# A change to a kernel

A Trainium2 kernel in Tile for eight cores. Each change is traced through the code before it is run; then its result is given, and at the end why.

## The inputs

From the reference program:

~~~python
kernel_name = 'mk_macaron_d2_jaxref_r4_281ae0'
~~~

The reference program's inputs, by name, type and shape, before any split over the cores:

~~~text
L0_attn_x: bfloat16 [16, 512, 256]
L0_attn_Wqkv: bfloat16 [3, 768, 256]
L0_attn_bqkv: bfloat16 [3, 768]
L0_attn_Wout: bfloat16 [3, 256, 256]
L0_attn_bout: bfloat16 [3, 256]
L0_ffn_W_up: bfloat16 [1024, 256]
L0_ffn_W_down: bfloat16 [256, 1024]
L0_ffn_W_q: bfloat16 [512, 256]
L0_ffn_keys: bfloat16 [4, 64, 2, 64]
L0_ffn_down_embed: bfloat16 [1024, 256]
L0_ffn_up_embed: bfloat16 [1024, 256]
L1_attn_Wq: bfloat16 [256, 256]
L1_attn_Wk: bfloat16 [256, 256]
L1_attn_Wv: bfloat16 [256, 256]
L1_ffn_W_r: bfloat16 [256, 256]
L1_ffn_W_k: bfloat16 [256, 256]
L1_ffn_W_v: bfloat16 [256, 256]
L1_ffn_mu_r: bfloat16 [256]
L1_ffn_mu_k: bfloat16 [256]
~~~

## The kernel

This version passes the check below.

~~~python
import functools
from contextlib import ExitStack
import numpy as np
import ml_dtypes
from concourse import mybir
from concourse.replica_groups import get_cc_xor_peer_info
BF = mybir.dt.bfloat16
F32 = mybir.dt.float32
I32 = mybir.dt.int32
U16 = mybir.dt.uint16
ALU = mybir.AluOpType
AF = mybir.ActivationFunctionType
AX = mybir.AxisListType
GROUP = [list(range(8))]
EPS = 1e-5
OFFSET = 8.0
SPAN = 60.0
LAG = 2.0
WARM = 10
LIMIT = float((75.0 * 4 / 257) ** 2)
def input_shard_spec():
    return {"L0_attn_x": (("core_a", "core_b", "hbm"), None, None)}
def kernel(tc, ins, outs):
    nc = tc.nc
    V, S, G, T = nc.vector, nc.scalar, nc.gpsimd, nc.tensor
    bf = ml_dtypes.bfloat16
    with tc.sbuf_pool(name="const", bufs=1) as cp, tc.sbuf_pool(name="work", bufs=2) as wk, \
            tc.psum_pool(name="psum", bufs=1) as pp, ExitStack() as late, ExitStack() as early:
        stg = early.enter_context(tc.sbuf_pool(name="stage", bufs=3))
        ep = early.enter_context(tc.sbuf_pool(name="early", bufs=1))
        wf = early.enter_context(tc.sbuf_pool(name="workf", bufs=2))
        banks = {"f": 4, "a": 3, "o": 1}
        def mm(name="mm", tag="a"):
            return pp.tile([128, 512], F32, name=name, tag=tag, bufs=banks[tag])
        def mmb(name="mmb", tag="a"):
            return pp.tile([128, 1024], BF, name=name, tag=tag, bufs=banks[tag])
        def table(arr, name):
            return nc.inline_tensor(np.ascontiguousarray(arr), name=name)
        X, XH, xin = [[], []], [[], []], []
        def load_x(b):
            t = stg.tile([128, 4, 256], BF, name=f"xin{b}", tag="st2")
            nc.sync.dma_start(out=t[:], in_=ins["L0_attn_x"][b].rearrange("(t p) f -> p t f", p=128))
            xin.append(t)
            for hf in range(2):
                xh = cp.tile([128, 2, 256], F32, name=f"X{b}{hf}")
                XH[b].append(xh)
                for i in range(2):
                    X[b].append(xh[:, i, :])
                    S.copy(out=xh[:, i, :], in_=t[:, 2 * hf + i, :])
        load_x(0)
        p_ = np.arange(128)
        ident = cp.tile([128, 128], BF, name="ident")
        nc.sync.dma_start(out=ident[:], in_=table(np.eye(128).astype(bf), "c_ident")[:])
        code = np.zeros((128, 128), np.int32)
        code[:, :64] = np.minimum(np.arange(64), 16)
        code[:, 64:] = np.arange(64)
        codet = cp.tile([128, 128], I32, name="codet")
        nc.sync.dma_start(out=codet[:], in_=table(code, "c_code")[:])
        nhalf = cp.tile([128, 8], F32, name="nhalf")
        V.memset(nhalf[:], -0.5)
        ones = cp.tile([128, 128], BF, name="ones")
        V.memset(ones[:], 1.0)
        epst = cp.tile([128, 128], BF, name="epst")
        V.memset(epst[:], 1e-9)
        flip = [0, 0]
        def evac(out, in_, scale=None):
            flip[0] ^= flip[1]
            if not flip[0]:
                if scale is None:
                    S.copy(out=out, in_=in_)
                else:
                    S.mul(out=out, in_=in_, mul=scale)
            else:
                if scale is None:
                    V.tensor_copy(out=out, in_=in_)
                else:
                    V.tensor_scalar(out=out, in0=in_, scalar1=scale, scalar2=None, op0=ALU.mult)
        def load_nat(src, n, k, name):
            t = stg.tile([128, n // 128, k], BF, name=name, tag="stage" if n * k > 131072 else "st2")
            nc.sync.dma_start(out=t[:], in_=src.rearrange("(a p) k -> p a k", p=128))
            return t
        def wtile(n, k, name):
            return cp.tile([128, k // 128, n], BF, name=name)
        def load_T(src, n, k, name, scale=None, out=None):
            nat = load_nat(src, n, k, name + "_n")
            if out is None:
                out = stg.tile([128, k // 128, n], BF, name=name, tag="stage" if n * k > 131072 else "st2")
            flat = out[:].rearrange("p a b -> p (a b)")
            blocks = [(kc, nb) for kc in range(k // 128) for nb in range(n // 128)]
            for s in range(0, len(blocks), 8):
                grp = blocks[s:s + 8]
                ps = mmb("wT")
                for j, (kc, nb) in enumerate(grp):
                    T.transpose(ps[:, j * 128:(j + 1) * 128], nat[:, nb, kc * 128:(kc + 1) * 128], ident[:])
                evac(flat[:, s * 128:(s + len(grp)) * 128], ps[:, :len(grp) * 128], scale)
            return out
        dbufs, idxs, negms, hTs, vps = [], [], [], [], []
        rr = {"h": 0, "d": 0, "i": 0, "v": 0, "n": 0}
        def nxt(key, lst):
            t = lst[rr[key] % len(lst)]
            rr[key] += 1
            return t
        downT = wtile(1024, 256, "downT")
        WupT = wtile(1024, 256, "WupT")
        WdT = wtile(256, 1024, "WdT")
        upE = cp.tile([128, 16, 256], BF, name="upE")
        WoT = [wtile(256, 256, f"WoT{r}") for r in range(2)]
        crow = cp.tile([1, 256], BF, name="crow")
        WrkT = [cp.tile([128, 2, 2, 256], BF, name=f"W{w}mix") for w in range(2)]
        WvT4 = wtile(256, 256, "WvT4")
        AqT = wtile(256, 256, "AqT")
        AkT = wtile(256, 256, "AkT")
        AvT = wtile(256, 256, "AvT")
        def prep_upE():
            for r in range(2):
                nc.sync.dma_start(out=upE[64 * r:64 * r + 64], in_=ins["L0_ffn_up_embed"].rearrange("(a p) k -> p a k", p=64))
        def prep_wo():
            for r in range(2):
                load_T(ins["L0_attn_Wout"][r], 256, 256, f"WoT{r}_t", scale=third, out=WoT[r])
            bo = stg.tile([1, 2, 256], BF, name="bo", tag="bo", bufs=1)
            nc.sync.dma_start(out=bo[:], in_=ins["L0_attn_bout"][0:2].unsqueeze(0))
            ps = mm("crps")
            for r in range(2):
                for c in range(2):
                    T.matmul(ps[0:1, 0:256], lhsT=bq[:, r, 4 + c:5 + c], rhs=WoT[r][:, c, :], start=(r == 0 and c == 0), stop=(r == 1 and c == 1))
            crf = stg.tile([1, 256], F32, name="crf", tag="crf", bufs=1)
            V.tensor_add(out=crf[:], in0=bo[:, 0, :], in1=bo[:, 1, :])
            V.scalar_tensor_tensor(out=crow[:], in0=crf[:], scalar=third, in1=ps[0:1, 0:256], op0=ALU.mult, op1=ALU.add)
        def prep_rwkv():
            mu = stg.tile([128, 2, 2], BF, name="mu", tag="mu")
            muf = stg.tile([128, 2, 2, 2], F32, name="muf", tag="muf")
            with nc.allow_non_contiguous_dma(reason="mu columns"):
                nc.sync.dma_start(out=mu[:, 0, :], in_=ins["L1_ffn_mu_r"].rearrange("(a p) -> p a", p=128))
                nc.sync.dma_start(out=mu[:, 1, :], in_=ins["L1_ffn_mu_k"].rearrange("(a p) -> p a", p=128))
            V.tensor_copy(out=muf[:, :, 0, :], in_=mu[:])
            V.tensor_scalar(out=muf[:, :, 1, :], in0=mu[:], scalar1=-1.0, scalar2=1.0, op0=ALU.mult, op1=ALU.add)
            for w, nm in enumerate(("L1_ffn_W_r", "L1_ffn_W_k")):
                base = load_T(ins[nm], 256, 256, f"W{w}base")
                for s in range(2):
                    for c in range(2):
                        V.tensor_scalar(out=WrkT[w][:, s, c, :], in0=base[:, c, :], scalar1=muf[:, w, s, c:c + 1], scalar2=None, op0=ALU.mult)
            load_T(ins["L1_ffn_W_v"], 256, 256, "WvT4_t", scale=0.25, out=WvT4)
        def prep_l1w():
            load_T(ins["L1_attn_Wq"], 256, 256, "AqT_t", scale=1.0 / 16.0, out=AqT)
            load_T(ins["L1_attn_Wk"], 256, 256, "AkT_t", out=AkT)
            load_T(ins["L1_attn_Wv"], 256, 256, "AvT_t", out=AvT)
        PREP = {
            "downT": lambda: load_T(ins["L0_ffn_down_embed"], 1024, 256, "downT_t", out=downT),
            "WupT": lambda: load_T(ins["L0_ffn_W_up"], 1024, 256, "WupT_t", out=WupT),
            "WdT": lambda: load_T(ins["L0_ffn_W_down"], 256, 1024, "WdT_t", out=WdT),
            "upE": prep_upE, "WoT": prep_wo, "rwkv": prep_rwkv, "l1w": prep_l1w,
        }
        ready = set()
        def need(name):
            if name not in ready:
                ready.add(name)
                PREP[name]()
        def layernorm(xs, out, tag, split=False):
            n = len(xs)
            st = wk.tile([128, 4, 6], F32, name="bnst")
            mv = wk.tile([128, 4, 2], F32, name="bnmv", bufs=4)
            for i in range(n):
                V.bn_stats(out=st[:, i, :], in_=xs[i])
                V.bn_aggr(out=mv[:, i, :], in_=st[:, i, :])
            rs = wk.tile([128, 4], F32, name="rstd", bufs=4)
            G.tensor_scalar(out=rs[:, 0:n], in0=mv[:, 0:n, 1], scalar1=EPS, scalar2=None, op0=ALU.add)
            G.tensor_tensor(out=rs[:, 0:n], in0=rs[:, 0:n], in1=nhalf[:, 0:n], op=ALU.pow)
            nb = wk.tile([128, 4], F32, name="nb", bufs=4)
            V.scalar_tensor_tensor(out=nb[:, 0:n], in0=mv[:, 0:n, 0], scalar=-1.0, in1=rs[:, 0:n], op0=ALU.mult, op1=ALU.mult)
            h = wk.tile([128, n, 256], BF, name=f"hln{n}")
            ps = mmb("hps", tag)
            psv = ps[:, 0:256 * n].rearrange("p (c t) -> p c t", c=2)
            for i in range(n):
                if split and i % 2:
                    V.tensor_scalar(out=h[:, i, :], in0=xs[i], scalar1=mv[:, i, 0:1], scalar2=rs[:, i:i + 1], op0=ALU.subtract, op1=ALU.mult)
                else:
                    S.activation(out=h[:, i, :], in_=xs[i], func=AF.Identity, scale=rs[:, i:i + 1], bias=nb[:, i:i + 1])
                for c in range(2):
                    T.transpose(psv[:, c, i * 128:(i + 1) * 128], h[:, i, c * 128:(c + 1) * 128], ident[:])
            V.tensor_copy(out=out, in_=psv)
        def layernorm_into(b, hf, hT, tag):
            layernorm(X[b][2 * hf:2 * hf + 2], hT[:, :, 2 + 256 * hf:258 + 256 * hf], tag, split=True)
        def layernorm_half(b, hf, tag):
            hT = wf.tile([128, 2, 256], BF, name="hTh", bufs=5)
            layernorm(X[b][2 * hf:2 * hf + 2], hT[:], tag)
            return hT
        def ffn_top(b, hf):
            hT = layernorm_half(b, hf, "f")
            yield 1.5
            def hs(c, i):
                return hT[:, c, i * 128:(i + 1) * 128]
            tops4 = wf.tile([128, 2, 4, 8], F32, name="tops4", bufs=4)
            for i in range(2):
                ps = mm("sim", "f")
                for c in range(2):
                    T.matmul(ps[:], lhsT=hs(c, i), rhs=Wsim[:, c, :], start=(c == 0), stop=(c == 1))
                sime = wf.tile([128, 4, 128], F32, name="sime")
                V.scalar_tensor_tensor(out=sime[:].bitcast(I32), in0=ps[:].rearrange("p (h k) -> p h k", h=4).bitcast(I32), scalar=-64,
                                       in1=codet[:].unsqueeze(1).to_broadcast([128, 4, 128]), op0=ALU.bitwise_and, op1=ALU.bitwise_or)
                top = wf.tile([128, 4, 2, 8], F32, name="top")
                for h in range(4):
                    for p in range(2):
                        V.max(out=top[:, h, p, :], in_=sime[:, h, p * 64:(p + 1) * 64])
                sums = wf.tile([128, 4, 8, 8], F32, name="sums")
                G.tensor_tensor(out=sums[:], in0=top[:, :, 0, :].unsqueeze(3).to_broadcast([128, 4, 8, 8]),
                                in1=top[:, :, 1, :].unsqueeze(2).to_broadcast([128, 4, 8, 8]), op=ALU.add)
                exy = wf.tile([128, 4, 2, 8], I32, name="exy")
                V.tensor_scalar(out=exy[:, :, 0, :], in0=top[:, :, 0, :].bitcast(I32), scalar1=63, scalar2=6, op0=ALU.bitwise_and, op1=ALU.logical_shift_left)
                V.tensor_scalar(out=exy[:, :, 1, :], in0=top[:, :, 1, :].bitcast(I32), scalar1=63, scalar2=None, op0=ALU.bitwise_and)
                ecand = wf.tile([128, 4, 8, 8], I32, name="ecand")
                G.tensor_tensor(out=ecand[:], in0=exy[:, :, 0, :].unsqueeze(3).to_broadcast([128, 4, 8, 8]),
                                in1=exy[:, :, 1, :].unsqueeze(2).to_broadcast([128, 4, 8, 8]), op=ALU.add)
                comb = sums[:].rearrange("p h i j -> p h (i j)")
                V.scalar_tensor_tensor(out=comb.bitcast(I32), in0=comb.bitcast(I32), scalar=-2048,
                                       in1=ecand[:].rearrange("p h i j -> p h (i j)"), op0=ALU.bitwise_and, op1=ALU.bitwise_or)
                for h in range(4):
                    V.max(out=tops4[:, i, h, :], in_=comb[:, h, :])
                yield 3.0
            return hT, tops4
        def ffn_rest(b, hf, hT, tops4):
            def hs(c, i):
                return hT[:, c, i * 128:(i + 1) * 128]
            t16 = tops4[:].rearrange("p i h k -> p (i h) k")
            z = wf.tile([128, 8, 8], F32, name="zz", bufs=2)
            V.tensor_tensor(out=z[:], in0=t16, in1=t16[:, :, 0:1].to_broadcast([128, 8, 8]), op=ALU.subtract)
            pe = wf.tile([128, 8, 8], F32, name="pexp", bufs=4)
            S.activation(out=pe[:], in_=z[:], func=AF.Exp)
            sm = wf.tile([128, 8], F32, name="psm")
            V.tensor_reduce(out=sm[:], in_=pe[:], axis=AX.X, op=ALU.add)
            rc = wf.tile([128, 8], F32, name="prc")
            V.reciprocal(out=rc[:], in_=sm[:])
            prob = wf.tile([128, 8, 8], F32, name="prob", bufs=4)
            G.tensor_tensor(out=prob[:], in0=pe[:], in1=rc[:].unsqueeze(2).to_broadcast([128, 8, 8]), op=ALU.mult)
            ei = wf.tile([128, 2, 32], I32, name="ei", bufs=2)
            V.tensor_scalar(out=ei[:], in0=tops4[:].rearrange("p i h k -> p i (h k)").bitcast(I32), scalar1=2047, scalar2=None, op0=ALU.bitwise_and)
            idx = nxt("i", idxs)
            em = wf.tile([128, 2, 32], I32, name="em", bufs=2)
            V.tensor_scalar(out=em[:], in0=ei[:], scalar1=1023, scalar2=None, op0=ALU.min)
            V.tensor_copy(out=idx[:, :, 0:32], in_=em[:])
            lohi = wf.tile([128, 2, 2, 32], I32, name="lohi", bufs=2)
            V.tensor_scalar(out=lohi[:, 0], in0=em[:], scalar1=63, scalar2=None, op0=ALU.bitwise_and)
            V.tensor_scalar(out=lohi[:, 1], in0=em[:], scalar1=6, scalar2=None, op0=ALU.logical_shift_right)
            lhb = wf.tile([128, 3, 2, 32], BF, name="lhb", bufs=4)
            V.tensor_copy(out=lhb[:, 0:2], in_=lohi[:])
            yield 1.0
            need("downT")
            dsel = wf.tile([128, 2, 32], F32, name="dsel", bufs=2)
            for i in range(2):
                db = nxt("d", dbufs)
                for n in range(2):
                    ps = mm("dps", "f")
                    for c in range(2):
                        T.matmul(ps[:], lhsT=hs(c, i), rhs=downT[:, c, n * 512:(n + 1) * 512], start=(c == 0), stop=(c == 1))
                    S.copy(out=db[:, 512 * n:512 * n + 512], in_=ps[:])
                if i % 2 == 0:
                    g = wf.tile([128, 2, 516], BF, name="gat")
                G.indirect_copy(g[:, i % 2, :], db[:], idx[:, i, :], i_know_this_is_slow=True)
                if i % 2:
                    gm = g[:, :, 0:512].rearrange("p i (a b) -> p i a b", b=16)
                    V.tensor_tensor(out=gm, in0=gm, in1=m16[:].unsqueeze(1).unsqueeze(1).to_broadcast([128, 2, 32, 16]), op=ALU.mult)
                    for w in (8, 4, 2):
                        V.tensor_tensor(out=gm[:, :, :, 0:w], in0=gm[:, :, :, 0:w], in1=gm[:, :, :, w:2 * w], op=ALU.add)
                    V.tensor_tensor(out=dsel[:, i - 1:i + 1, :], in0=gm[:, :, :, 0], in1=gm[:, :, :, 1], op=ALU.add)
                yield 1.5
            need("WupT")
            hid = wf.tile([128, 8, 256], BF, name="hid", bufs=4)
            for n in range(0, 8, 2):
                ps = mm("ups", "f")
                for j in range(2):
                    for c in range(2):
                        T.matmul(ps[:, j * 256:(j + 1) * 256], lhsT=WupT[:, c, (n + j) * 128:(n + j + 1) * 128], rhs=hT[:, c, :], start=(c == 0), stop=(c == 1))
                th = wf.tile([128, 512], BF, name="hth", bufs=2)
                S.activation(out=th[:], in_=ps[:], func=AF.Tanh, scale=0.5)
                V.scalar_tensor_tensor(out=hid[:, n:n + 2, :].rearrange("p n t -> p (n t)"), in0=th[:], scalar=1.0, in1=ps[:], op0=ALU.add, op1=ALU.mult)
                yield 0.5
            u = wf.tile([128, 2, 32], F32, name="uu", bufs=2)
            V.tensor_tensor(out=u[:], in0=prob[:].rearrange("p (i h) k -> p i (h k)", i=2), in1=dsel[:], op=ALU.mult)
            uth = wf.tile([128, 2, 32], F32, name="uth", bufs=2)
            S.activation(out=uth[:], in_=u[:], func=AF.Tanh, scale=0.5)
            V.scalar_tensor_tensor(out=lhb[:, 2], in0=uth[:], scalar=1.0, in1=u[:], op0=ALU.add, op1=ALU.mult)
            lhT = wf.tile([128, 3, 2, 32], BF, name="lhT", bufs=4)
            V.transpose(out=lhT[:].rearrange("p a i g -> p (a i g)"), in_=lhb[:].rearrange("p a i g -> p (a i g)"))
            need("upE")
            need("WdT")
            yield 0.5
            for i in range(2):
                y = mm("yps", "f")
                for c in range(8):
                    T.matmul(y[:, 0:256], lhsT=hid[:, c, i * 128:(i + 1) * 128], rhs=WdT[:, c, :], start=(c == 0), stop=False, skip_group_check=True)
                pr = wf.tile([128, 2, 32, 2], BF, name="pr")
                V.tensor_copy(out=pr[:], in_=lhT[:, 0:2, i, :].unsqueeze(3).to_broadcast([128, 2, 32, 2]))
                oB = wf.tile([128, 32, 64], BF, name="oB")
                V.tensor_tensor(out=oB[:].rearrange("p g (e t) -> p g e t", t=2), in0=pr[:, 0].unsqueeze(2).to_broadcast([128, 32, 32, 2]),
                                in1=io128[:, 0:64].rearrange("p (e t) -> p e t", t=2).unsqueeze(1).to_broadcast([128, 32, 32, 2]), op=ALU.is_equal)
                oA = wf.tile([128, 32, 16], BF, name="oA")
                V.tensor_tensor(out=oA[:].rearrange("p g (e t) -> p g e t", t=2), in0=pr[:, 1].unsqueeze(2).to_broadcast([128, 32, 8, 2]),
                                in1=io128[:, 0:16].rearrange("p (e t) -> p e t", t=2).unsqueeze(1).to_broadcast([128, 32, 8, 2]), op=ALU.is_equal)
                oW = wf.tile([128, 32, 16], BF, name="oW")
                G.tensor_tensor(out=oW[:], in0=lhT[:, 2, i, :].unsqueeze(2).to_broadcast([128, 32, 16]), in1=oA[:], op=ALU.mult)
                wt = wf.tile([128, 16, 64], BF, name="wt")
                sa = [mm("sps0", "f"), mm("sps1", "f")]
                for g_ in range(32):
                    for q in range(4):
                        qs = slice(32 * q, 32 * q + 32)
                        r = q // 2
                        T.matmul(sa[q % 2][64 * r:64 * r + 64, g_ * 16:(g_ + 1) * 16], lhsT=oB[qs, g_, :], rhs=oW[qs, g_, :], start=True, stop=True)
                for q in range(2):
                    S.copy(out=wt[:, :, 32 * q:32 * q + 32].rearrange("p c g -> p g c"), in_=sa[q][:].rearrange("p (g c) -> p g c", g=32))
                for c in range(16):
                    for r in range(2):
                        rs_ = slice(64 * r, 64 * r + 64)
                        T.matmul(y[rs_, 0:256], lhsT=wt[rs_, c, :], rhs=upE[rs_, c, :], start=False, stop=(c == 15), skip_group_check=True)
                V.scalar_tensor_tensor(out=X[b][2 * hf + i], in0=y[:, 0:256], scalar=0.25, in1=X[b][2 * hf + i], op0=ALU.mult, op1=ALU.add)
                yield 4.0
        def dilated(b, hf, guard):
            hT = layernorm_half(b, hf, "a")
            yield 1.5
            oT, pend = [], []
            def pv_part(at, vp, g, box):
                if g == 0:
                    box.append(mm("ops", "o"))
                for c in range(2):
                    for o in range(2):
                        hd = 8 * c + 2 * g + o
                        T.matmul(box[0][:, hd * 17:(hd + 1) * 17], lhsT=at[:, 2 * c + o, :], rhs=vp[:, hd, :], start=True, stop=True)
                if g == 3:
                    ov = box[0][:, 0:272].rearrange("p (h d) -> p h d", h=16)
                    rc = wf.tile([128, 16], F32, name="orc")
                    V.reciprocal(out=rc[:], in_=ov[:, :, 16])
                    on = wf.tile([128, 256], BF, name="on")
                    V.tensor_tensor(out=on[:].rearrange("p (h d) -> p h d", h=16), in0=ov[:, :, 0:16], in1=rc[:].unsqueeze(2).to_broadcast([128, 16, 16]), op=ALU.mult)
                    box[0] = on
            def norm_part(box, ot, sl):
                on = box[0]
                otp = mmb("otp")
                for c in range(2):
                    T.transpose(otp[:, c * 128:(c + 1) * 128], on[:, c * 128:(c + 1) * 128], ident[:])
                V.tensor_copy(out=ot[:, :, sl], in_=otp[:, 0:256].rearrange("p (c q) -> p c q", c=2))
            for r in range(2):
                qm = wf.tile([128, 2, 2, 256], BF, name="qm", bufs=3)
                kk = wf.tile([128, 2, 256], BF, name="kk", bufs=3)
                ps = mm("qps")
                for c in range(2):
                    for k in range(2):
                        T.matmul(ps[:, c * 256:(c + 1) * 256], lhsT=WqkvT[r][:, k, c * 128:(c + 1) * 128], rhs=hT[:, k, :], start=(k == 0), stop=(k == 1))
                for c in range(2):
                    S.activation(out=qm[:, c, 0, :], in_=ps[:, c * 256:(c + 1) * 256], func=AF.Identity, scale=fcolt[:, 0:1], bias=bqm[:, r, c, 0:1])
                    V.tensor_scalar(out=qm[:, c, 1, :], in0=ps[:, c * 256:(c + 1) * 256], scalar1=fcolt[:, 1:2], scalar2=bqm[:, r, c, 1:2], op0=ALU.mult, op1=ALU.add)
                ps = mm("kps")
                for c in range(2):
                    for k in range(2):
                        T.matmul(ps[:, c * 256:(c + 1) * 256], lhsT=WqkvT[r][:, k, 256 + c * 128:256 + (c + 1) * 128], rhs=hT[:, k, :], start=(k == 0), stop=(k == 1))
                for c in range(2):
                    S.activation(out=kk[:, c, :], in_=ps[:, c * 256:(c + 1) * 256], func=AF.Identity, bias=bkv[:, r, c:c + 1])
                yield 1.5
                ot = wf.tile([128, 2, 256], BF, name=f"oT{r}", bufs=3)
                oT.append(ot)
                for s in range(2):
                    sl = slice(s * 128, (s + 1) * 128) if r == 0 else slice(s, s + 255, 2)
                    vps_ = mm("vps")
                    for k in range(2):
                        T.matmul(vps_[:, 0:256], lhsT=hT[:, k, sl], rhs=WqkvT[r][:, k, 512:768], start=(k == 0), stop=(k == 1))
                    vp = nxt("v", vps)
                    S.copy(out=vp[:, :, 0:16], in_=vps_[:, 0:256].rearrange("p (h d) -> p h d", h=16))
                    bd = None
                    if guard:
                        nm = nxt("n", negms)
                        for g in range(4):
                            sp = mm("sps1")
                            for c in range(2):
                                for o in range(2):
                                    T.matmul(sp[:, (2 * c + o) * 128:(2 * c + o + 1) * 128], lhsT=qm[32 * g:32 * g + 32, c, o, sl], rhs=kk[32 * g:32 * g + 32, c, sl], start=True, stop=True)
                            V.tensor_reduce(out=nm[:, g, 0:4], in_=sp[:].rearrange("p (j k) -> p j k", j=4), axis=AX.X, op=ALU.max, negate=True)
                        nps = mmb("nps")
                        T.transpose(nps[:, 0:128], nm[:].rearrange("p g j -> p (g j)"), ident[:])
                        bd = wf.tile([128, 4, 128], BF, name="bd", bufs=2)
                        V.tensor_tensor(out=bd[:], in0=nps[:, 0:128].unsqueeze(1).to_broadcast([128, 4, 128]), in1=m4[:], op=ALU.mult)
                    box = []
                    for g in range(4):
                        sp = mm("sps2")
                        gs = slice(32 * g, 32 * g + 32)
                        if guard:
                            T.matmul(sp[:], lhsT=ones[gs, :], rhs=bd[gs].rearrange("p j q -> p (j q)"), start=True, stop=False, skip_group_check=True)
                        for c in range(2):
                            T.matmul(sp[:, c * 256:(c + 1) * 256], lhsT=kk[gs, c, sl], rhs=qm[gs, c, :, sl], start=not guard, stop=True, skip_group_check=True)
                        at = wf.tile([128, 4, 128], BF, name="at", bufs=4)
                        S.activation(out=at[:].rearrange("p j q -> p (j q)"), in_=sp[:], func=AF.Exp)
                        pend.append(functools.partial(pv_part, at, vp, g, box))
                        if g == 3:
                            pend.append(functools.partial(norm_part, box, ot, sl))
                        while len(pend) > 2:
                            pend.pop(0)()
                        yield 0.65
            while pend:
                pend.pop(0)()
            yield 0.5
            need("WoT")
            for i in range(2):
                y = mm("ayps")
                T.matmul(y[:, 0:256], lhsT=ones[0:1, :], rhs=crow[:], start=True, stop=False)
                for r in range(2):
                    for c in range(2):
                        T.matmul(y[:, 0:256], lhsT=oT[r][:, c, i * 128:(i + 1) * 128], rhs=WoT[r][:, c, :], start=False, stop=(r == 1 and c == 1))
                V.tensor_tensor(out=X[b][2 * hf + i], in0=y[:, 0:256], in1=X[b][2 * hf + i], op=ALU.add)
                yield 0.5
        def rwkv(b, hf, hT, tag, final=None):
            need("rwkv")
            t0 = 2 + 256 * hf
            ka = wk.tile([128, 2, 256], BF, name="ka")
            ps = mm("rk", tag)
            for d in range(2):
                for s in range(2):
                    for c in range(2):
                        T.matmul(ps[:, d * 256:(d + 1) * 256], lhsT=WrkT[1][:, s, c, d * 128:(d + 1) * 128], rhs=hT[:, c, t0 - s:t0 - s + 256], start=(s + c == 0), stop=(s + c == 2))
            rl = wk.tile([128, 512], BF, name="rl")
            S.activation(out=rl[:], in_=ps[:], func=AF.Relu)
            V.tensor_tensor(out=ka[:].rearrange("p d t -> p (d t)"), in0=rl[:], in1=rl[:], op=ALU.mult)
            yield 1.0
            ps = mm("rr", tag)
            for i in range(2):
                for s in range(2):
                    for c in range(2):
                        T.matmul(ps[:, i * 256:(i + 1) * 256], lhsT=hT[:, c, t0 - s + i * 128:t0 - s + (i + 1) * 128], rhs=WrkT[0][:, s, c, :], start=(s + c == 0), stop=(s + c == 2))
            th = wk.tile([128, 512], BF, name="th")
            S.activation(out=th[:], in_=ps[:], func=AF.Tanh, scale=0.5)
            pv = mm("rv", tag)
            for i in range(2):
                for d in range(2):
                    T.matmul(pv[:, i * 256:(i + 1) * 256], lhsT=ka[:, d, i * 128:(i + 1) * 128], rhs=WvT4[:, d, :], start=(d == 0), stop=(d == 1))
            tt = wk.tile([128, 512], F32, name="tt", bufs=1)
            V.scalar_tensor_tensor(out=tt[:], in0=th[:], scalar=1.0, in1=pv[:], op0=ALU.add, op1=ALU.mult)
            out = XH[b][hf] if final is None else final[:, 4 * b + 2 * hf:4 * b + 2 * hf + 2, :]
            V.tensor_tensor(out=out[:].rearrange("p i f -> p (i f)"), in0=XH[b][hf][:].rearrange("p i f -> p (i f)"), in1=tt[:], op=ALU.add)
            yield 1.5
        BLK = [(j, j) for j in range(4)] + [(0, 1), (0, 2), (0, 3), (2, 3), (1, 2), (1, 3)]
        BIDX = {v: k for k, v in enumerate(BLK)}
        def l1_proj(b, hf, hT, q, kr, v, tag):
            layernorm_into(b, hf, hT, tag)
            yield 1.5
            need("l1w")
            t0 = 2 + 256 * hf
            ps = mm("l1qp", tag)
            for d in range(2):
                for c in range(2):
                    T.matmul(ps[:, d * 256:(d + 1) * 256], lhsT=AqT[:, c, d * 128:(d + 1) * 128], rhs=hT[:, c, t0:t0 + 256], start=(c == 0), stop=(c == 1))
            S.copy(out=q[:, :, 256 * hf:256 * hf + 256], in_=ps[:].rearrange("p (d t) -> p d t", d=2))
            ps = mm("l1kp", tag)
            for o in range(2):
                for c in range(2):
                    T.matmul(ps[:, o * 256:(o + 1) * 256], lhsT=hT[:, c, t0 + o:t0 + o + 255:2], rhs=AkT[:, c, :], start=(c == 0), stop=(c == 1))
            V.tensor_copy(out=kr[:, hf, :], in_=ps[:])
            ps = mm("l1vp", tag)
            for i in range(2):
                for c in range(2):
                    T.matmul(ps[:, i * 256:(i + 1) * 256], lhsT=hT[:, c, t0 + i * 128:t0 + (i + 1) * 128], rhs=AvT[:, c, :], start=(c == 0), stop=(c == 1))
            S.copy(out=v[:, 2 * hf:2 * hf + 2, :].rearrange("p i f -> p (i f)"), in_=ps[:])
            yield 1.5
        def l1_scores(b, snd, q, kr):
            pa = [mm("l1s0"), mm("l1s1")]
            pb = mm("l1s2")
            def smm(out, j, s0, s1):
                for c in range(2):
                    T.matmul(out, lhsT=kr[:, c, j * 128:(j + 1) * 128], rhs=q[:, c, s0 * 128:s1 * 128], start=(c == 0), stop=(c == 1))
            for j in range(4):
                smm(pa[0][:, j * 128:(j + 1) * 128], j, j, j + 1)
            smm(pa[1][:, 0:384], 0, 1, 4)
            smm(pa[1][:, 384:512], 2, 3, 4)
            smm(pb[:, 0:256], 1, 2, 4)
            S.copy(out=snd[0][:, :, b].rearrange("p s k f -> p k s f"), in_=pa[0][:].rearrange("p (k s f) -> p k s f", k=4, s=8))
            S.copy(out=snd[1][:, :, b, 0:4, :].rearrange("p s k f -> p k s f"), in_=pa[1][:].rearrange("p (k s f) -> p k s f", k=4, s=8))
            V.tensor_copy(out=snd[1][:, :, b, 4:6, :].rearrange("p s k f -> p k s f"), in_=pb[:, 0:256].rearrange("p (k s f) -> p k s f", k=2, s=8))
            yield 1.0
        def exchange(out, in_, sem):
            inc = cc.remote_dma_broadcast_einops(out.rearrange("p r x -> p (r x)").rearrange("p (r y) -> p r y", r=8), in_.rearrange("p s x -> p (s x)").rearrange("p (s y) -> p s y", s=8), remote_sem=sem, rearrange="R p S f -> S p R f")
            cc.wait_inc(sem, inc, acquire=[out])
        def l1_softmax(rcv, n, c):
            m = lp.tile([128, n], F32, name=f"l1m{c}")
            V.tensor_reduce(out=m[:], in_=rcv[:].rearrange("p b f -> p f b"), axis=AX.X, op=ALU.max)
            ex = lp.tile([128, 16, n], BF, name=f"l1ex{c}")
            for eng, sl in ((V, slice(0, 6)), (G, slice(12, 16)), (V, slice(6, 12))):
                w = sl.stop - sl.start
                eng.tensor_tensor(out=rcv[:, sl], in0=rcv[:, sl], in1=m[:].unsqueeze(1).to_broadcast([128, w, n]), op=ALU.subtract)
                S.activation(out=ex[:, sl], in_=rcv[:, sl], func=AF.Exp)
            ps = mm("l1sum")
            for k in range(16):
                T.matmul(ps[:, 0:n], lhsT=ident[:], rhs=ex[:, k, :], start=(k == 0), stop=(k == 15))
            rc = lp.tile([128, n], F32, name=f"l1rc{c}")
            V.reciprocal(out=rc[:], in_=ps[:, 0:n])
            rb = lp.tile([128, n], BF, name=f"l1rb{c}")
            V.tensor_copy(out=rb[:], in_=rc[:])
            V.tensor_tensor(out=ex[:], in0=ex[:], in1=rb[:].unsqueeze(1).to_broadcast([128, 16, n]), op=ALU.mult)
            return ex
        def l1_prep(b, att, at):
            dg = at[:, 0:4, :].rearrange("p k (r f) -> p r k f", r=8)
            V.tensor_tensor(out=dg, in0=att[0][:, :, b], in1=trit[:, 0, :].rearrange("p (r f) -> p r f", r=8).unsqueeze(2).to_broadcast([128, 8, 4, 16]), op=ALU.mult)
            V.tensor_tensor(out=at[:, 0:4, :], in0=at[:, 0:4, :], in1=trit[:, 1, :].unsqueeze(1).to_broadcast([128, 4, 128]), op=ALU.add)
            S.copy(out=at[:, 4:10, :].rearrange("p k (r f) -> p r k f", r=8), in_=att[1][:, :, b])
            yield 1.0
        def l1_out(b, hf, at, v, tag):
            y = mm("l1y", tag)
            for s in (2 * hf, 2 * hf + 1):
                for j in range(4):
                    lhs = at[:, BIDX[(j, s)], :] if j <= s else epst[:]
                    T.matmul(y[:, (s % 2) * 256:(s % 2) * 256 + 256], lhsT=lhs, rhs=v[:, j, :], start=(j == 0), stop=(j == 3))
            V.tensor_tensor(out=XH[b][hf][:].rearrange("p i f -> p (i f)"), in0=y[:], in1=XH[b][hf][:].rearrange("p i f -> p (i f)"), op=ALU.add)
            yield 1.0
        snd = [cp.tile([128, 8, 2, k, 16], F32, name=f"l1snd{k}") for k in (4, 6)]
        vv = [cp.tile([128, 4, 256], BF, name=f"l1v{b}") for b in range(2)]
        def half(b, hf, st, guard):
            if st is None:
                st = yield from ffn_top(b, hf)
            yield from ffn_rest(b, hf, *st)
            yield from dilated(b, hf, guard)
            st = yield from ffn_top(b, hf)
            yield from ffn_rest(b, hf, *st)
        def chain(*gens):
            for g in gens:
                yield from g
        def paced(gen, rate):
            for cost in gen:
                yield cost * rate
        def ln_stream(b, hf, hT, tag):
            layernorm_into(b, hf, hT, tag)
            yield 1.5
        def run(*streams):
            clock = [z[0] for z in streams]
            after = [set(z[2]) if len(z) > 2 else set() for z in streams]
            left = set(range(len(streams)))
            out = {}
            while left:
                cur = min((clock[k], k) for k in left if not after[k] & left)[1]
                try:
                    clock[cur] += next(streams[cur][1])
                except StopIteration as end:
                    out[cur] = end.value
                    left.remove(cur)
                    for k in left:
                        if cur in after[k]:
                            clock[k] = max(clock[k], clock[cur])
            return out
        third = 1.0 / 3.0
        WqkvT = [wtile(768, 256, f"WqkvT{r}") for r in range(2)]
        bq = cp.tile([128, 2, 6], BF, name="bq")
        bqm = cp.tile([128, 2, 2, 2], F32, name="bqm")
        bkv = cp.tile([128, 2, 2], F32, name="bkv")
        brow = cp.tile([1, 2, 512], BF, name="brow")
        fro = cp.tile([128, 4], F32, name="fro")
        fmax = cp.tile([32, 32], F32, name="fmax")
        fmt = cp.tile([32, 32], F32, name="fmt")
        fm1 = cp.tile([1, 1], F32, name="fm1")
        flag = cp.tile([1, 1], I32, name="flag")
        Wsim = cp.tile([128, 2, 512], BF, name="Wsim")
        fcol = np.zeros((128, 4), np.float32)
        fcol[:, 0] = (p_ % 32 < 16) * 0.25
        fcol[:, 1] = (p_ % 32 >= 16) * 0.25
        fcol[:, 2] = 8 * (p_ // 32)
        fcol[:, 3] = -0.5
        fcolt = cp.tile([128, 4], F32, name="fcolt")
        nc.sync.dma_start(out=fcolt[:], in_=table(fcol, "c_fcol")[:])
        m4 = cp.tile([128, 4, 128], BF, name="m4")
        m4n = np.broadcast_to((p_[:, None] % 32 == np.arange(4)[None])[:, :, None], (128, 4, 128)).astype(bf)
        nc.sync.dma_start(out=m4[:], in_=table(m4n, "c_m4")[:])
        tri = np.zeros((128, 2, 128), np.float32)
        tri[:, 0] = np.arange(128)[None] >= p_[:, None]
        tri[:, 1] = (1 - tri[:, 0]) * 1e-9
        trit = cp.tile([128, 2, 128], BF, name="trit")
        nc.sync.dma_start(out=trit[:], in_=table(tri.astype(bf), "c_tri")[:])
        blk16 = cp.tile([128, 128], F32, name="blk16")
        nc.sync.dma_start(out=blk16[:], in_=table((p_[:, None] // 16 == p_[None] // 16).astype(np.float32), "c_blk16")[:])
        m16 = cp.tile([128, 16], BF, name="m16")
        nc.sync.dma_start(out=m16[:], in_=table((p_[:, None] % 16 == np.arange(16)[None]).astype(bf), "c_m16")[:])
        io128 = cp.tile([128, 128], BF, name="io128")
        nc.sync.dma_start(out=io128[:], in_=table(np.tile(np.arange(128), (128, 1)).astype(bf), "c_io128")[:])
        for j in range(2):
            t = ep.tile([128, 1024], BF, name=f"dbuf{j}")
            dbufs.append(t)
        for j in range(4):
            t = cp.tile([128, 2, 33], U16, name=f"idx{j}")
            G.memset(t[:], 0)
            idxs.append(t)
        for j in range(2):
            t = cp.tile([128, 4, 32], BF, name=f"negm{j}")
            G.memset(t[:], 0.0)
            negms.append(t)
        for j in range(4):
            t = cp.tile([128, 2, 514], BF, name=f"hT{j}")
            G.memset(t[:, :, 0:2], 0.0)
            hTs.append(t)
        for j in range(3):
            t = cp.tile([128, 16, 17], BF, name=f"vp{j}")
            G.memset(t[:], 1.0)
            vps.append(t)
        def prep_sim():
            wq = stg.tile([128, 4, 256], BF, name="wq", tag="st2")
            for p in range(2):
                nc.sync.dma_start(out=wq[64 * p:64 * p + 64], in_=ins["L0_ffn_W_q"][256 * p:256 * p + 256, :].rearrange("(h n) c -> n h c", n=64))
            keyn = stg.tile([128, 2, 128], BF, name="keyn", tag="st2")
            nc.sync.dma_start(out=keyn[:], in_=ins["L0_ffn_keys"].rearrange("h k p n -> (h k) (p n)").rearrange("(a q) f -> q a f", q=128))
            kT = stg.tile([128, 4, 2, 64], BF, name="kTbd", tag="st2")
            V.memset(kT[:], 0.0)
            ps = mmb("kps")
            for a in range(2):
                T.transpose(ps[:, a * 128:(a + 1) * 128], keyn[:, a, :], ident[:])
            for p in range(2):
                V.tensor_copy(out=kT[64 * p:64 * p + 64, :, p, :], in_=ps[64 * p:64 * p + 64, 0:256].rearrange("q (h k) -> q h k", h=4))
            for c in range(2):
                ps = mm("wsps")
                for h in range(4):
                    T.matmul(ps[:, h * 128:(h + 1) * 128], lhsT=wq[:, h, c * 128:(c + 1) * 128], rhs=kT[:, h].rearrange("q p k -> q (p k)"), start=True, stop=True)
                evac(Wsim[:, c, :], ps[:])
            yield 1.0
        def prep_attn():
            load_x(1)
            yield 1.0
            for r in range(2):
                load_T(ins["L0_attn_Wqkv"][r], 768, 256, f"WqkvT{r}", out=WqkvT[r])
                yield 2.0
            for r in range(2):
                with nc.allow_non_contiguous_dma(reason="bias columns"):
                    nc.sync.dma_start(out=bq[:, r, :], in_=ins["L0_attn_bqkv"][r].rearrange("(a p) -> p a", p=128))
                for o in range(2):
                    V.tensor_scalar(out=bqm[:, r, :, o], in0=bq[:, r, 0:2], scalar1=fcolt[:, o:o + 1], scalar2=None, op0=ALU.mult)
                V.tensor_copy(out=bkv[:, r, :], in_=bq[:, r, 2:4])
            nc.sync.dma_start(out=brow[:], in_=ins["L0_attn_bqkv"][0:2, 0:512].unsqueeze(0))
            for r in range(2):
                psw = [mm("gram") for _ in range(2)]
                for w in range(2):
                    for c in range(2):
                        o_ = psw[w][:, c * 128:(c + 1) * 128]
                        f0 = w * 256 + c * 128
                        for k in range(2):
                            T.matmul(o_, lhsT=WqkvT[r][:, k, f0:f0 + 128], rhs=WqkvT[r][:, k, f0:f0 + 128], start=(k == 0), stop=False)
                        T.matmul(o_, lhsT=brow[:, r, f0:f0 + 128], rhs=brow[:, r, f0:f0 + 128], start=False, stop=True)
                gq = stg.tile([128, 2, 128], F32, name=f"gq{r}", tag="st2")
                V.tensor_tensor(out=gq[:], in0=psw[0][:, 0:256].rearrange("p (c f) -> p c f", c=2), in1=blk16[:].unsqueeze(1).to_broadcast([128, 2, 128]), op=ALU.mult)
                V.tensor_tensor(out=gq[:], in0=psw[1][:, 0:256].rearrange("p (c f) -> p c f", c=2), in1=gq[:], op=ALU.mult)
                V.tensor_reduce(out=fro[:, 2 * r:2 * r + 2], in_=gq[:], axis=AX.X, op=ALU.add)
                yield 2.0
            for name in ("downT", "WupT", "upE", "WdT"):
                need(name)
                yield 3.0
            ps = mm("frops")
            T.matmul(ps[0:4, 0:128], lhsT=fro[:], rhs=blk16[:], start=True, stop=True)
            V.memset(fmax[:], 0.0)
            V.tensor_reduce(out=fmax[0:4, 0:1], in_=ps[0:4, 0:128], axis=AX.X, op=ALU.max)
            V.transpose(out=fmt[:], in_=fmax[:])
            V.tensor_reduce(out=fm1[:], in_=fmt[0:1, 0:4], axis=AX.X, op=ALU.max)
            V.tensor_scalar(out=flag[:], in0=fm1[:], scalar1=LIMIT, scalar2=None, op0=ALU.is_lt)
        ENG = mybir.EngineType
        with tc.manual_schedule(engines={ENG.PE, ENG.Activation}):
            st0 = run((0.0, ffn_top(0, 0)), (0.6, ffn_top(0, 1)), (0.5, prep_sim()), (3.5, prep_attn()))
        early_ready = set(ready)
        flip[1] = 1
        def body(guard):
            ready.clear()
            ready.update(early_ready)
            halves = [(b, hf) for b in range(2) for hf in range(2)]
            streams = [(OFFSET * k, paced(half(b, hf, st0.get(k), guard), 1.0 - OFFSET * k / SPAN)) for k, (b, hf) in enumerate(halves)]
            tags = (("a", "a"), ("a", "f"))
            for b in range(2):
                hr, hq = nxt("h", hTs), nxt("h", hTs)
                q = wk.tile([128, 2, 512], BF, name="l1q")
                kr = wk.tile([128, 2, 512], BF, name="l1k")
                n = len(streams)
                for hf in range(2):
                    streams.append((0.0, ln_stream(b, hf, hr, tags[b][hf]), (2 * b + hf,) + ((n,) if hf else ())))
                for hf in range(2):
                    streams.append((0.0, chain(rwkv(b, hf, hr, tags[b][hf]), l1_proj(b, hf, hq, q, kr, vv[b], tags[b][hf])), (n, n + hf)))
                streams.append((0.0, l1_scores(b, snd, q, kr), (n + 2, n + 3)))
            run(*streams)
        safe = nc.values_load(flag[0:1, 0:1], min_val=0, max_val=1)
        with tc.If(safe == 1) as cond:
            body(False)
        with cond.Else():
            body(True)
        early.close()
        lp = late.enter_context(tc.sbuf_pool(name="late", bufs=1, reuse_waits="tile"))
        rcv = [lp.tile([128, 16, n], F32, name=f"l1rcv{n}") for n in (64, 96)]
        att = [lp.tile([128, 8, 2, k, 16], BF, name=f"l1att{k}") for k in (4, 6)]
        mine = lp.tile([128, 8, 256], BF, name="mine")
        every = lp.tile([128, 8, 8, 256], BF, name="every")
        with tc.collective(replica_groups=GROUP, shared_outs=[rcv[0][:], rcv[1][:], att[0][:], att[1][:], every[:]], sems=8) as cc:
            for c in range(2):
                exchange(rcv[c][:].rearrange("p (s b) f -> p s (b f)", s=8), snd[c][:].rearrange("p s b k f -> p s (b k f)"), cc.sems[c])
            for c, n in enumerate((64, 96)):
                ex = l1_softmax(rcv[c], n, c)
                exchange(att[c][:].rearrange("p r b k f -> p r (b k f)"), ex[:].rearrange("p (s b) f -> p s (b f)", s=8), cc.sems[2 + c])
            warm = mm("warm", "o")
            for k in range(WARM):
                T.matmul(warm[:], lhsT=ident[:], rhs=att[0][:].rearrange("p r b k f -> p (r b k f)")[:, 512 * (k % 2):512 * (k % 2) + 512], start=True, stop=True)
            full = outs[0].rearrange("(r b) (t p) f -> b t p r f", b=2, p=128)
            def send(b, lo, hi):
                sl = slice(4 * b + lo, 4 * b + hi)
                sem = cc.sems[4 + (4 * b + lo) // 2]
                for arm in tc.SwitchCoreId([mybir.EngineType.Pool, mybir.EngineType.SP]):
                    rank = arm.logical % 8
                    peers = {r: get_cc_xor_peer_info(arm.logical - rank + r, r, node_id_4=arm.node_id_4) for r in range(1, 8)}
                    if rank == 0:
                        cc.wait_inc(sem, sum(bin(z.peer_dma_mask).count("1") for z in peers.values()), acquire=[every[:, :, sl, :]])
                        for t in range(lo, hi):
                            nc.sync.dma_start(out=full[b, t][:, 0:1], in_=mine[:, 4 * b + t, :].unsqueeze(1))
                            nc.sync.dma_start(out=full[b, t][:, 1:8], in_=every[:, 1:8, 4 * b + t, :])
                    else:
                        to = peers[rank]
                        cc.remote_dma(every[:, rank, sl, :], mine[:, sl, :], remote_sem=sem, pid=to.peer_pid, routing_id=to.peer_routing_id, dma_engine_mask=to.peer_dma_mask)
            def tail(b, hf, at, hT):
                yield from l1_out(b, hf, at, vv[b], "fa"[hf])
                layernorm_into(b, hf, hT, "fa"[hf])
                yield 1.5
            def tail_end(b, hf, hT):
                yield from rwkv(b, hf, hT, "fa"[hf], final=mine)
                send(b, 2 * hf, 2 * hf + 2)
            streams = []
            for b in range(2):
                at = lp.tile([128, 10, 128], BF, name="l1at", bufs=2)
                hT = nxt("h", hTs)
                n = len(streams)
                streams.append((LAG * 2 * b, l1_prep(b, att, at)))
                for hf in range(2):
                    streams.append((LAG * (2 * b + hf), tail(b, hf, at, hT), (n,) + ((n + 1,) if hf else ())))
                for hf in range(2):
                    streams.append((LAG * (2 * b + hf), tail_end(b, hf, hT), (n + 1, n + 1 + hf)))
            run(*streams)
~~~

## The check

Each version is built for the chip and then run in the instruction-level simulator with its race detector on. The run must end, and the outputs must be finite and agree with the reference within bounds. A version can fail by a data race, a semaphore race, a deadlock, NaN or inf, wrong values, a read of memory that it has not written, or a refusal by the build. The simulator fills memory that was never written with NaN and refuses most reads of bytes that still belong to an earlier tile. Tile gives a tile its slot at its first write; tiles of one tag take their slots in the order in which the code first writes them, while other ready work may be reordered; a deadlock over slots is found when the kernel is built.

## Change 1, to the kernel above

~~~diff
--- before.py
+++ after.py
@@ -13,8 +13,8 @@
 AX = mybir.AxisListType
 GROUP = [list(range(8))]
 EPS = 1e-5
-OFFSET = 8.0
-SPAN = 60.0
+OFFSET = 6.0
+SPAN = 80.0
 LAG = 2.0
 WARM = 10
 LIMIT = float((75.0 * 4 / 257) ** 2)
@@ -29,7 +29,7 @@
         stg = early.enter_context(tc.sbuf_pool(name="stage", bufs=3))
         ep = early.enter_context(tc.sbuf_pool(name="early", bufs=1))
         wf = early.enter_context(tc.sbuf_pool(name="workf", bufs=2))
-        banks = {"f": 4, "a": 3, "o": 1}
+        banks = {"f": 3, "a": 3, "o": 1, "y": 1}
         def mm(name="mm", tag="a"):
             return pp.tile([128, 512], F32, name=name, tag=tag, bufs=banks[tag])
         def mmb(name="mmb", tag="a"):
@@ -284,7 +284,7 @@
             need("WdT")
             yield 0.5
             for i in range(2):
-                y = mm("yps", "f")
+                y = mm("yps", "y")
                 for c in range(8):
                     T.matmul(y[:, 0:256], lhsT=hid[:, c, i * 128:(i + 1) * 128], rhs=WdT[:, c, :], start=(c == 0), stop=False, skip_group_check=True)
                 pr = wf.tile([128, 2, 32, 2], BF, name="pr")
~~~

### Trace

1. The hunks in order.
   - Constants: `OFFSET` goes from 8.0 to 6.0 and `SPAN` from 60.0 to 80.0. Both feed only the `streams` list in `body`.
   - `banks`: tag "f" goes from 4 to 3 and a new tag "y" gets 1. "a" stays 3 and "o" stays 1.
   - `ffn_rest`: `y = mm("yps", "y")` replaces tag "f". The tile is still [128, 512] F32.

2. PSUM space. Each `mm` tile is 512 × 4 = 2048 bytes per partition, one bank. Each `mmb` tile is 1024 × 2 = 2048 bytes, also one bank. Before: 4 + 3 + 1 = 8 banks. After: 3 + 3 + 1 + 1 = 8. The Trainium skill's PSUM page gives 8 banks per partition, so the total is exact. `banks[tag]` is looked up with "f", "a", "o", "y"; the strings "fa"[hf] and `tags` yield only "f" or "a". No lookup misses.

3. Pacing. The rate is 1.0 − OFFSET·k/SPAN. Before, k = 3 gave 1 − 24/60 = 0.6. After, k = 0, 1, 2, 3 give 1.0, 0.925, 0.85, 0.775, with starts 0, 6, 12, 18. All rates are positive. The interleaving of the four `half` generators changes, so order-dependent sharing needs testing.

4. Does any tile on "f" now need four live slots? In `ffn_rest`, per i, the old live set was y plus `sa` (two tiles): 3 of 4. Now `sa` takes two of 3 "f" slots and y takes the "y" slot. Inside one generator step (between yields) the code runs whole: y first written by the `hid` matmuls, `sa` written and read by `S.copy`, y finished by the `upE` matmuls, then read by `V.scalar_tensor_tensor`. No yield falls between allocation of y and its last read. So for i = 0 then i = 1, or another half's y, the next first write follows the earlier read in code order. With one slot the next `hid` matmul waits for that read; the read depends only on earlier instructions. No cycle.

5. Do other "f" tiles span yields? `sim`: written and read by `sime` before the yield. `dps`: read by `S.copy` at once. `ups`: read by Tanh and by `hid`. `layernorm` `hps`: read by `tensor_copy` inside. `rwkv` with tag "f": `rr` is read before `rv` is read; two live at most, with `rk` released before. `l1_proj`: one each. `l1_y`: one. The peak simultaneous need is two of three.

6. The first-write order in PE under manual scheduling: `ffn_top(0,0)`, `ffn_top(0,1)`, `prep_sim`, `prep_attn` use "f" for `hps` and `sim`, each read before the next yield. These are traced in code order on PE and Activation. `need("WdT")` in `prep_attn` uses tag "a". No use of "y" there. Three slots suffice.

7. The y accumulation: c = 0 has start=True over a whole bank; the `upE` matmuls accumulate at partitions 0–63 and 64–127 on columns 0–255, bits set by all 128 columns. `sa` use start=True in other banks. Could the row-tile writes collide? For r = 0 rows 0–63 write partitions 0–63; r = 1 rows 64–127 write partitions 64–127. The skill's collision rule concerns one bank × quadrant, and these quadrants differ. Bank identity of y alters nothing here.

8. Rotating lists and multi-buffered tiles across the new interleave. `dbufs` has two; db is written and read by `G.indirect_copy` in one step. `idxs` has four, and idx is held over yields: obtained in the first step, read at i = 0 and i = 1. Four halves at most hold one each, so could a fifth `nxt` wrap onto a live one? A half reaches its second use only after its first is finished. But rotation is global: a slow half may hold idx while others take four more. That span costs about 1 + 1.5 units; another half's successive `ffn_rest` uses are separated by all of `dilated`, over 10 units. Four others cannot fit.

9. `wf` tiles held over yields: `hTh` bufs=5, with `hT` held through a whole stage. With starts 0, 6, 12, 18, at most one in use per half, four together, st0's two among them. Could a fifth allocation in between hit one still held by a slow half? For that all five slots must be held, which needs five later allocations while one is held. `ffn_rest` holds hT for about 5 after 7.5 in `ffn_top`: roughly 12 to 15 units. `dilated` holds it about 12 to 14 units. 10. Step 9 needs real times. `ffn_rest` costs 14.5, `dilated` 16.4, `ffn_top` 7.5. `hTh` allocations after the first two fall at 12.0, 14.5, 18.0, 19.4, 30.7, 30.9, 35.1, 34.6, 44.6 and 47.8. The longest hold of a tile allocated in `body` is about 15, and no such hold spans five later ones.

11. `vps` has three fixed tiles, so a rewrite traced before the last `pv_part` would give wrong numbers. Starts of s: half 0 at 17.5, 20.1, 24.2, 26.8; half 1 at 22.19, 24.59, 28.39, 30.99. The entry at 24.59 reuses the tile of 20.1, whose g=3 part pops at 24.2. The entry at 26.8 reuses 22.19's, popped at 24.59. In the second pair, 39.39 reuses 35.46's, popped at 38.95, and 41.16 reuses 37.38's, popped at 39.39. Every reuse follows the read, some narrowly.

12. `ops` has one bank held across yields, and `at` has four slots. Starvation would need one half's g=2 and g=3 both between the other's g=2 and g=3. Half 0 has 25.5 and 26.15; half 1 has 25.80 and 26.40. Half 2 has 40.05 and 40.60; half 3 has 40.40 and 40.90. Only one falls inside each time, so the open box can finish.

13. Forecast: a pass. The riskiest new access is y's single bank, closed by `V.scalar_tensor_tensor` before `yield 4.0`. A smaller doubt remains in the phase of `at` and `ops`.

Verdict before the run: it passes the check (chance of passing: 85 in 100).

### Result

The version passed the check.

## Why change 1 passed

A near version deadlocked:

~~~text
concourse.bass_interp.DeadlockException: Deadlock detected!
Tile ops_2213 (needed by I-2214, InstMatmult from kernel.py::325) is waiting for a slot of tag 'o' of pool 'psum' (bufs=1); all of that tag's slots are held by ops_2020.
If the tiles on a line above must be live at the same time, raise bufs= for their tag or give some of them another tag.
Core 0, ins I-2215, InstMatmult from kernel.py::325 deadlocked waiting for instruction I-2214, InstMatmult from kernel.py::325 to start in instruction I-2215
Core 0, ins I-2216, InstMatmult from kernel.py::325 deadlocked waiting for instruction I-2214, InstMatmult from kernel.py::325 to start in instruction I-2216
[cut]
~~~

From that version to this one:

~~~diff
--- before.py
+++ after.py
@@ -14,6 +14,6 @@
 GROUP = [list(range(8))]
 EPS = 1e-5
-OFFSET = 8.0
-SPAN = 100.0
+OFFSET = 6.0
+SPAN = 80.0
 LAG = 2.0
 WARM = 10
@@ -30,5 +30,5 @@
         ep = early.enter_context(tc.sbuf_pool(name="early", bufs=1))
         wf = early.enter_context(tc.sbuf_pool(name="workf", bufs=2))
-        banks = {"f": 4, "a": 3, "o": 1}
+        banks = {"f": 3, "a": 3, "o": 1, "y": 1}
         def mm(name="mm", tag="a"):
             return pp.tile([128, 512], F32, name=name, tag=tag, bufs=banks[tag])
@@ -285,5 +285,5 @@
             yield 0.5
             for i in range(2):
-                y = mm("yps", "f")
+                y = mm("yps", "y")
                 for c in range(8):
                     T.matmul(y[:, 0:256], lhsT=hid[:, c, i * 128:(i + 1) * 128], rhs=WdT[:, c, :], start=(c == 0), stop=False, skip_group_check=True)
~~~

The place most likely to break was tag "o", with `banks` giving it 1 slot. In `dilated`, `len(pend) > 2` makes `ops` open at g=2 and close at the next pass's g=0, or at the final flush. Closing first-writes `orc`, then `on`. First writes of one tag follow code order, a settled Tile rule, so `ops` tiles must close in the order they open. Otherwise the later holder's `orc` must come first, while its `ops` waits for the earlier one's slot.

From `paced`, in this version half 0 holds `ops` 21.4–24.2, 25.5–26.8, 28.1–29.4; half 1 23.39–24.59, 25.80–28.39, 29.59–30.79. Halves 2 and 3 also close in opening order. The line that keeps it right is `OFFSET = 6.0` with `SPAN = 80.0`.

With 8.0 and 100.0, half 1 opens at 27.69 and closes at 30.26; half 0 opens at 28.10 and flushes at 29.40. Half 0 would close first while waiting for half 1. The message shows just that shape: `ops_2213` waiting while `ops_2020` holds the only slot. The message does not name the halves, but its numbers do. After half 1 opens `ops` at 27.69, that step traces 4 matmuls. Half 2's `ffn_rest` step at 27.76 traces 8 tiles and 175 instructions. Half 0's step at 28.10 traces two tiles, two matmuls and one activation before its own `ops`, which is then number 2020 + 193 = 2213. No other pair of passes in that pacing closes out of order. The original 8.0 and 60.0 gives half 1 26.55–28.97, before 29.40. The move to "y" leaves tag "o" alone; the pacing without that move was not run.

On a chip. No chip run of this version is shown, and a pass in the simulator leaves that open.

The trace in hindsight. The forecast was right; step 12 reached the right resource, the one `ops` slot, by a wrong condition. "Starvation would need one half's g=2 and g=3 both between the other's g=2 and g=3" is false: in the near version half 1 has 27.69 and 28.29, half 0 has 28.10 and 28.75, so one falls inside, yet the build deadlocked. What matters is opening order against closing order, through `orc`. Step 12 also tried only two pairs of passes. Step 11's "30.99" is 30.79 (6 + 26.8 × 0.925); its conclusion stands. Step 6 is wrong to list `prep_sim` and `prep_attn` among the users of "f": all their PSUM tiles take the default tag "a", and only the two `ffn_top` streams use "f" there, so three slots still suffice. In step 10 the longest hold of a tile allocated in `body` is 13.0 (7.5 + 5.5), not about 15; its conclusion stands for those tiles. The pass settles the `at` and `ops` doubt of step 13 for this pacing.

To carry over. When pacing constants of interleaved streams change, list when each stream opens and closes a single-slot tile held across yields; if the closing writes share another tag, the closes must keep the opening order.
